# A change to a kernel

A Trainium2 kernel in raw Bass. Each change is traced through the code before it is run; then its result is given, and at the end why.

## The inputs

The reference program's inputs, by name, type and shape:

~~~text
x: float32 [32, 256, 256]
ctx_2048: float32 [32, 77, 512]
g_xattn: float32 [1]
g_ffn: float32 [1]
L0_xattn_w_qkv: float32 [768, 256]
L0_xattn_w_proj: float32 [256, 256]
L0_xattn_b_proj: float32 [256]
L0_ffn_router_gate: float32 [256, 8]
L0_ffn_gate_w: float32 [8, 256, 1024]
L0_ffn_up_w: float32 [8, 256, 1024]
L0_ffn_down_w: float32 [8, 1024, 256]
~~~

## The kernel

This version passes the check below. Parts that the changes do not touch are left out, as marked.

~~~python
import concourse.bass as bass
from concourse import mybir
from contextlib import ExitStack
F32, F16, BF16, I32, U16 = mybir.dt.float32, mybir.dt.float16, mybir.dt.bfloat16, mybir.dt.int32, mybir.dt.uint16
ALU = mybir.AluOpType
ACT = mybir.ActivationFunctionType
AX = mybir.AxisListType.X
B, N, C, NC = 32, 256, 256, 77
H, D = 16, 16
NK = NC + N
T = B * N
E, I, K = 8, 1024, 2
CAP = int(1.25 * ((T * K + E - 1) // E))
TS = 256
REGION = T + TS
NT = T * K // TS + E - 1
ROW = C + 4
WPIECE = 6 * 512
WS = 64.0
EPS = 1e-5
USES = [(3, "post", 0), (4, "post", 1), (5, "pre", 0), (6, "post", 2), (7, "post", 3), (8, "pre", 1),
        (9, "post", 4), (10, "pre", 2), (11, "pre", 3)]
PRE = sum(u[1] == "pre" for u in USES)
W_SLOTS = (1, 12, 13)
def uses_of(body):
    return [u for u in USES if (body >= 1 if u[1] == "post" else body < B - 1)]
def use(body, kind, k):
    if isinstance(body, int):
        before = sum(len(uses_of(b)) for b in range(-1, body))
        return before + [u[1:] for u in uses_of(body)].index((kind, k))
    return (body - 1) * len(USES) + len(uses_of(-1)) + len(uses_of(0)) + [u[1:] for u in USES].index((kind, k))
class At:
    def __init__(self, n, half, par):
        self.n, self.half, self.par = n, half, par
    def next(self):
        return At(self.n + 1, self.half + self.par, 1 - self.par)
    def prev(self):
        return At(self.n - 1, self.half - (1 - self.par), 1 - self.par)
def at(n):
    return At(n, n // 2, n % 2)
def settle(eng, waits_over):
    eng.sem_inc(waits_over, 1)
def wait(eng, sem, value):
    if isinstance(value, int) and value <= 0:
        return
    eng.wait_ge(sem, value)
def flamingo_block(nc, x, ctx_kT, ctx, g_xattn, g_ffn, wqkvT, wprojT, b_proj, router_w, gate_w, up_w, down_w, out):
    slots = nc.dram_tensor("slots", [E * REGION + TS, ROW], F32).ap()
    wsplit = nc.dram_tensor("wsplit", [E, 4, 128, WPIECE], F16).ap()
    q_turn = nc.dram_tensor("q_turn", [2, 8, D, 2, 2, 2 * N], F16).ap()
    k_turn = nc.dram_tensor("k_turn", [2, 8, D, 2, 2, 2 * NK], F16).ap()
    ctx_stack = ExitStack()
    with ctx_stack:
        def sb(name, shape, dt=F32):
            return ctx_stack.enter_context(nc.sbuf_tensor(name, shape, dt))
        def sem(name):
            return ctx_stack.enter_context(nc.semaphore(name))
        bank = [ctx_stack.enter_context(nc.psum_tensor(f"pair{i}", [128, 2, 512], F32)) for i in range(2)]
        ptx_ps = ctx_stack.enter_context(nc.psum_tensor("ptx_ps", [128, 512], F32))
        ptc_ps = ctx_stack.enter_context(nc.psum_tensor("ptc_ps", [128, 512], F32))
        o_ps = ctx_stack.enter_context(nc.psum_tensor("o_ps", [128, 512], F32))
        misc = ctx_stack.enter_context(nc.psum_tensor("misc", [128, 512], F32))
# ... lines 63 to 70 left out
        before = sb("before", [128, 8, 8])
# ... lines 72 to 94 left out
        ve2 = sb("ve2", [128, 2])
        rs1 = sb("rs1", [128, 2])
        rs2 = sb("rs2", [128, 2])
        xn = sb("xn", [128, 2, 256])
        xTh = sb("xTh", [128, 2, 256], F16)
        xTl = sb("xTl", [128, 2, 256], F16)
        qs = sb("qs", [128, 2, 2, N], F16)
        ks = sb("ks", [128, 2, 2, NK], F16)
        qst = sb("qst", [128, 2, 4, 2, N], F16)
        kst = sb("kst", [128, 2, 4, 2, NK], F16)
        vh = sb("vh", [128, 2, 3, H, D + 1], F16)
        vl = sb("vl", [128, 2, 3, H, D], F16)
        negmax = sb("negmax", [128, 2, 2])
        p = sb("p", [128, 2, 2, NK])
        p_high = p[:].bitcast(BF16)[:, :, :, 1:2 * NK:2]
        pl = sb("pl", [128, 2, 2, NK], F16)
        ptx = sb("ptx", [128, 2, 2, 2, 2, 128], U16)
        ptc = sb("ptc", [NC, 2, 2, 2, 128], U16)
        ident_b = sb("ident_b", [128, 128], BF16)
        ident_h = sb("ident_h", [128, 128], F16)
        rden = sb("rden", [128, 16])
        o = sb("o", [128, 2, 256])
        oTh = sb("oTh", [128, 2, 256], F16)
        oTl = sb("oTl", [128, 2, 256], F16)
        row = sb("row", [128, 2, 2, ROW])
        xn2T = sb("xn2T", [128, 2, 256])
        lmax = sb("lmax", [128, 2])
        lg = sb("lg", [128, 2, 8])
        ex = sb("ex", [128, 2, 8])
        esum = sb("esum", [128, 2])
        pr = sb("pr", [128, 2, 8])
        gt = sb("gt", [128, 2, 8, 8])
        eq = sb("eq", [128, 2, 8, 8])
        rank = sb("rank", [128, 2, 8])
        oh = sb("oh", [128, 2, 2, 8])
        ohp = sb("ohp", [128, 2, 2, 8])
        pg = sb("pg", [128, 2, 2])
        den = sb("den", [128, 2])
        gsel = sb("gsel", [128, 2, 2])
        sel = sb("sel", [128, 2, 8], F16)
        seen = sb("seen", [128, 8], F16)
# ... lines 136 to 197 left out
        s_dve = sem("dve_order")
# ... lines 199 to 216 left out
        turned, ptx_out, ptc_out = sem("probs_turned"), sem("ptx_out"), sem("ptc_out")
        pv_done, o_out = sem("pv_done"), sem("o_out")
        xn2t_ready, lg_ready, ex_ready, sel_ready, idx_ready = (
            sem("xn2t_ready"), sem("logits_ready"), sem("router_exp"), sem("sel_ready"), sem("idx_ready"))
# ... lines 221 to 232 left out
        def pre_use(b, k):
            return use(b.n - 1, "pre", k)
        def post_use(b, k):
            return use(b.n + 1, "post", k)
        def head_at(b, h, lag, heads, post, pre):
            n = h - lag
            if n < 0:
                return (b.prev(), n + H) if post else None
            if n >= H:
                return (b.next(), n - H) if pre else None
            return (b, n) if heads else None
        class Chain:
            def __init__(self, eng, s, after=None):
                self.eng, self.s, self.base, self.n, self.after = eng, s, 0, 0, after
            def __call__(self, ins):
                self.n += 1
                ins.then_inc(self.s, 1)
                self.eng.wait_ge(self.s, self.base + self.n)
                if self.after:
                    settle(self.eng, self.after)
            def rest(self):
                self.base, self.n = self.base + self.n, 0
        def batches(eng, body, chain=None):
            def part(*a):
                if chain:
                    chain.rest()
                body(*a)
            part(at(-1), False, False, True)
            part(at(0), True, False, True)
            part(at(1), True, True, True)
            part(at(2), True, True, True)
            if chain:
                chain.rest()
                start = chain.base
            with eng.Fori(1, (B - 2) // 2) as i:
                for j in (1, 2):
                    if chain:
                        chain.n = 0
                        chain.base = start + (i - 1) * (2 * chain.per) + (j - 1) * chain.per
                    body(At(2 * i + j, i + j // 2, j % 2), True, True, True)
                    if chain:
                        assert chain.n == chain.per, (chain.n, chain.per)
            if chain:
                chain.base, chain.n = start + (B - 4) * chain.per, 0
            part(at(B - 1), True, True, False)
            part(at(B), False, True, False)
        def tiles(eng, body, chain=None):
            def part(*a):
                if chain:
                    chain.rest()
                body(*a)
# ... lines 284 to 290 left out
            with eng.Fori(1, (NT - 1) // 2) as i:
                for j in (1, 2):
                    if chain:
                        chain.n = 0
                        chain.base = start + (i - 1) * (2 * chain.per) + (j - 1) * chain.per
                    body(At(2 * i + j, i + j // 2, j % 2))
                    if chain:
                        assert chain.n == chain.per, (chain.n, chain.per)
            if chain:
                chain.base, chain.n = start + (NT - 3) * chain.per, 0
            part(at(NT))
        block = ctx_stack.enter_context(nc.Block())
        @block.sync
        def _(sp):
            def load_batch(b):
                par = b.par
                wait(sp, xn_ready, b.n - 1)
                sp.dma_start(xb[:, par], x[bass.ds(b.n, 1)].rearrange("a (t p) c -> p (a t) c", p=128)).then_inc(s_x[par], 16)
                wait(sp, ctx_split, 2 * (b.n - 1))
                sp.dma_start(ckraw[:, par], ctx_kT[bass.ds(b.n, 1)].rearrange("a p c k -> p (a c) k")).then_inc(s_ck[par], 16)
                sp.dma_start(cvraw[:, par], ctx[bass.ds(b.n, 1), :, C:].rearrange("a k c -> k (a c)")).then_inc(s_cv[par], 16)
            def load_weights(b, e, q):
                wait(sp, w_split, 3 * (b.n - 1))
                for k, w in enumerate((gate_w, up_w)):
                    sp.dma_start(wst[:, b.par, k].rearrange("p (k c) -> p k c", k=2),
                                 w[bass.ds(e, 1), :, bass.ds(q * 256, 256)].rearrange("a (k p) c -> p (a k) c", p=128)
                                 ).then_inc(s_w[b.par], 16)
                sp.dma_start(wst[:, b.par, 2].rearrange("p (k c) -> p k c", k=2),
                             down_w[bass.ds(e, 1), bass.ds(q * 256, 256), :].rearrange("a (k p) c -> p (a k) c", p=128)
                             ).then_inc(s_w[b.par], 16)
            def stack(b):
                for step, turn_, made, stacks, saved, stacked in ((1, q_turn, qs, qst, q_saved, q_stacked),
# ... lines 323 to 327 left out
                    for s in (0, 1):
                        copies = turn_[b.par].rearrange("h d i j n -> (h d) i j n")
                        copies = copies[:, :, s] if step == 1 else copies[:, s]
                        sp.dma_start(copies, made[:, s].rearrange("p c n -> p (c n)").unsqueeze(1).to_broadcast(
                            [128, 2, 2 * (N if step == 1 else NK)])).then_inc(saved, 16)
                    wait(sp, pv_done, 16 * (b.n - 1))
                    settle(sp, sp_waits_over)
                    sp.wait_ge(saved, 32 * (b.n + 1))
                    sp.dma_start(stacks[:, b.par].rearrange("p a c n -> p a (c n)"),
                                 turn_[b.par].rearrange("(a h) d i j n -> (h d i j) a n", h=2)).then_inc(stacked[b.par], 16)
            def store_weights(b, e, q):
                sp.wait_ge(w_split, 3 * (b.n + 1))
                sp.dma_start(wsplit[bass.ds(e, 1), bass.ds(q, 1)].rearrange("a q p c -> p (a q c)"),
                             wout[:, b.par].rearrange("p s c -> p (s c)")).then_inc(s_wst[b.par], 16)
            def load_residual(b):
                wait(sp, s_xst[b.par], 16 * b.half)
                wait(sp, row_ready, b.n - 1)
                sp.dma_start(xr[:, b.par], x[bass.ds(b.n, 1)].rearrange("a (t p) c -> p (a t) c", p=128)).then_inc(s_xr[b.par], 16)
            def store_x1(b):
                sp.wait_ge(x1_ready, b.n + 1)
                sp.dma_start(out[bass.ds(b.n * N, N)].rearrange("(t p) c -> p t c", p=128), xr[:, b.par]).then_inc(s_xst[b.par], 16)
# ... lines 349 to 364 left out
            def step(b, q0, q2):
                load_batch(b.next().next())
                store_x1(b.prev())
                load_residual(b.next())
                stack(b.next())
                store_weights(b, *q0)
                load_weights(b.next().next(), *q2)
# ... lines 372 to 391 left out
            def load_tile(t):
                e = nc.values_load(tabs[0:1, 0, bass.ds(t.n, 1)], engines=(mybir.EngineType.SP,), min_val=0, max_val=E - 1,
                                   skip_runtime_bounds_check_because="the table is clipped")
                r0 = nc.values_load(tabs[0:1, 1, bass.ds(t.n, 1)], engines=(mybir.EngineType.SP,), min_val=0, max_val=E * REGION,
                                    skip_runtime_bounds_check_because="the table is clipped")
                new = nc.values_load(tabs[0:1, 2, bass.ds(t.n, 1)], engines=(mybir.EngineType.SP,), min_val=0, max_val=1,
                                     skip_runtime_bounds_check_because="it is a comparison's result")
                wait(sp, gf_ready, t.n - 1)
                sp.dma_start(xe[:, t.par], slots[bass.ds(r0, TS)].rearrange("(s p) c -> p s c", p=128)).then_inc(s_xe[t.par], 16)
                wait(sp, y_filled, t.n - 1)
                sp.dma_start(wb[:, t.par], wsplit[bass.ds(e, 1)].rearrange("a q p c -> p (a q) c"),
                             cond=new).then_inc(s_wl[t.par], 16)
# ... lines 404 to 413 left out
        def _(pool):
# ... lines 415 to 437 left out
            def body(b, heads, post, pre):
                nb, lb = b.next(), b.prev()
                for h in range(H):
                    if heads:
                        g = b.n * H + h
                        pool.wait_ge(expd, g + 1)
                        wait(pool, turned, g - 1)
                        pool.tensor_tensor(pl[:, h % 2], p[:, h % 2], p_high[:, h % 2], ALU.subtract).then_inc(plow, 1)
                    if pre and h == 0:
                        pool.wait_ge(ve1_ready, nb.n + 1)
                        pool.tensor_tensor(rs1[:], ve1[:], mhalf[:], ALU.pow).then_inc(rs1_ready, 1)
                    if pre and h in (2, 3):
                        if h == 2:
                            wait(pool, k_saved, 32 * nb.n)
                        else:
                            wait(pool, pv_done, 16 * (nb.n - 1))
                        src, high, low_, loaded, made = (
                            (ckraw[:, nb.par], ks[:, 0, :, 0:NC], ks[:, 1, :, 0:NC], s_ck, s_kh) if h == 2 else
                            (cvraw[:, nb.par].rearrange("p (h d) -> p h d", h=H), vh[0:NC, nb.par, 0, :, 0:D],
                             vl[0:NC, nb.par, 0], s_cv, s_vh))
                        pool.wait_ge(loaded[nb.par], 16 * (nb.half + 1))
                        settle(pool, pool_waits_over)
                        pool.tensor_copy(high, src).then_inc(made, 1)
                        pool.wait_ge(made, nb.n + 1)
                        pool.tensor_tensor(low_, src, high, ALU.subtract).then_inc(ctx_split, 1)
                    if post and h == 4:
                        pool.wait_ge(ve2_ready, lb.n + 1)
                        pool.tensor_tensor(rs2[:], ve2[:], mhalf[:], ALU.pow).then_inc(rs2_ready, 1)
                    if post and 11 <= h < 15:
                        c, t = (h - 11) // 2, (h - 11) % 2
                        pool.wait_ge(idx_ready, lb.n + 1)
                        settle(pool, pool_waits_over)
                        pool.indirect_dma_start(out=slots[:], out_offset=bass.IndirectOffsetOnAxis(ap=idx[:, lb.par, c, t:t + 1], axis=0),
                                                in_=row[:, lb.par, t], in_offset=None).then_inc(s_scat[lb.par], 16)
            batches(pool, body)
            pool.wait_ge(s_padi, 2)
            for e in range(E):
                for s in (0, 1):
                    pool.indirect_dma_start(out=slots[:], out_offset=bass.IndirectOffsetOnAxis(ap=padi[:, s, e:e + 1], axis=0),
                                            in_=padrow[:, s], in_offset=None).then_inc(s_pads, 16)
            pool.wait_ge(s_dummy, 32)
            for par in (0, 1):
                pool.wait_ge(s_xst[par], 16 * B // 2)
            def add_tile(t):
                pool.wait_ge(y_out, t.n + 1)
                wait(pool, s_add, 32 * t.n)
                settle(pool, pool_waits_over)
                for s in (0, 1):
                    pool.indirect_dma_start(out=out[:], out_offset=bass.IndirectOffsetOnAxis(ap=toki[:, t.par, s:s + 1], axis=0),
                                            in_=y[:, t.par, s], in_offset=None, compute_op=ALU.add).then_inc(s_add, 16)
# ... lines 488 to 493 left out
        def _(act):
# ... lines 495 to 497 left out
            def ctx_out(b, h):
                g = b.n * H + h
                act.wait_ge(turned, g + 1)
                wait(act, pv_done, g - 1)
                act.copy(ptc[:, h % 2].rearrange("p s t q -> p (s t q)"), ptc_ps[0:NC].bitcast(U16)[:, 0:512]).then_inc(ptc_out, 1)
            def body(b, heads, post, pre):
                nb, lb = b.next(), b.prev()
                for h in range(H):
                    if bh := head_at(b, h, 2, heads, post, pre):
                        ctx_out(*bh)
                    if heads:
                        g = b.n * H + h
                        act.wait_ge(maxed, g + 1)
                        wait(act, turned, g - 1)
                        for t in (0, 1):
                            last = act.activation(p[:, h % 2, t], bank[h % 2][:, t, 0:NK], ACT.Exp,
                                                  bias=negmax[:, h % 2, t:t + 1])
                        last.then_inc(expd, 1)
                    for slot, kind, k in USES:
                        if slot != h or not (post if kind == "post" else pre):
                            continue
                        if kind == "post" and k in (0, 2):
                            act.wait_ge(filled, post_use(lb, k) + 1)
                        if kind == "post" and k == 0:
                            act.copy(oTh[:].rearrange("p k t -> p (k t)"), misc[:]).then_inc(ot_hi, 1)
                        if kind == "post" and k == 2:
                            act.copy(xn2T[:].rearrange("p k t -> p (k t)"), misc[:]).then_inc(emptied, 1)
                        if kind == "post" and k == 3:
                            act.wait_ge(lg_ready, lb.n + 1)
                            act.activation(ex[:], lg[:], ACT.Exp).then_inc(ex_ready, 1)
                        if kind == "pre":
                            act.wait_ge(filled, pre_use(nb, k) + 1)
                            if k == 1:
                                wait(act, q_saved, 32 * nb.n)
                            if k == 2:
                                wait(act, k_saved, 32 * nb.n)
                            dst, src = (
                                (xTh[:].rearrange("p k t -> p (k t)"), misc[:]) if k == 0 else
                                (qs[:, 0].rearrange("p c t -> p (c t)"), misc[:]) if k == 1 else
                                (ks[:, 0, :, NC:NK], misc[:].rearrange("p (c t) -> p c t", c=2)) if k == 2 else
                                (vh[:, nb.par, 1:3, :, 0:D], misc[:].rearrange("p (t h d) -> p t h d", t=2, h=H)))
                            act.copy(dst, src).then_inc(pre_hi, 1)
                    if heads and h in W_SLOTS:
                        n = W_SLOTS.index(h)
                        if n == 0:
                            act.wait_ge(s_w[b.par], 48 * (b.half + 1))
                            wait(act, s_wst[b.par], 16 * b.half)
                        act.mul(wout[:, b.par, n], wst[:, b.par, n], WS).then_inc(w_high, 1)
            batches(act, body)
            def turned_high(t):
                act.wait_ge(et_filled, t.n + 1)
                act.copy(eTh[:, t.par].rearrange("p k t -> p (k t)"), misc[:]).then_inc(et_hi, 1)
            def high(t, c):
                u = t.n * 8 + c
                act.wait_ge(mult_done, u + 1)
                act.copy(hh[:, c % 4], h32[:, c % 2]).then_inc(hhi_done, 1)
# ... lines 554 to 572 left out
        def _(pe):
            def mm(out_, l, r, start, stop, **kw):
                return pe.matmul(out_, l, r, start=start, stop=stop, **kw)
            def three(dst, lh, ll, rh, rl):
                for n, (l, r) in enumerate(((lh, rh), (ll, rh), (lh, rl))):
                    for k in (0, 1):
                        last = mm(dst, l(k), r(k), n == 0 and k == 0, n == 2 and k == 1)
                return last
            def turn(src, width=128):
                for k in (0, 1):
                    for t in (0, 1):
                        last = pe.transpose(misc[:, k * 256 + t * 128:k * 256 + t * 128 + 128],
                                            src(t, k), ident[:])
                return last
            def scores(b, h):
                g = b.n * H + h
                wait(pe, expd, g - 1)
                c, pair, rows = h // 8, h % 8 // 2, slice(64 * (h % 2), 64 * (h % 2) + 64)
                for t in (0, 1):
                    last = mm(bank[h % 2][:, t, 0:NK], qst[rows, b.par, pair, c, t * 128:t * 128 + 128],
                              kst[rows, b.par, pair, c], True, True)
                last.then_inc(scored, 1)
            def turn_probs(b, h):
                g = b.n * H + h
                pe.wait_ge(plow, g + 1)
                wait(pe, ptx_out, g)
                wait(pe, ptc_out, g)
                for s, (src, i_, dt) in enumerate(((p_high, ident_b, BF16), (pl[:], ident_h, F16))):
                    cdst, xdst = ptc_ps[0:NC].bitcast(dt), ptx_ps[:].bitcast(dt)
                    for t in (0, 1):
                        pe.transpose(cdst[:, (s * 2 + t) * 128:(s * 2 + t) * 128 + 128], src[:, h % 2, t, 0:NC], i_[:])
                        for k in (0, 1):
                            at_ = ((s * 2 + k) * 2 + t) * 128
                            last = pe.transpose(xdst[:, at_:at_ + 128], src[:, h % 2, t, NC + k * 128:NC + k * 128 + 128], i_[:])
                last.then_inc(turned, 1)
            def values(b, h):
                g = b.n * H + h
                pe.wait_ge(ptx_out, g + 1)
                pe.wait_ge(ptc_out, g + 1)
                if h % 8 == 0:
                    wait(pe, o_out, 2 * b.n + h // 8)
                if h == 0:
                    pe.wait_ge(emptied, pre_use(b, 3) + 1)
                par = h % 2
                for t in (0, 1):
                    at_ = ((h % 8) * 2 + t) * 17
                    whole, plain = o_ps[:, at_:at_ + 17], o_ps[:, at_:at_ + 16]
                    for k in range(3):
                        n = NC if k == 0 else 128
                        hi, lo = ((ptc[:, par, s, t] if k == 0 else ptx[:, par, s, k - 1, t]).bitcast(dt)
                                  for s, dt in ((0, BF16), (1, F16)))
                        mm(whole, hi, vh[0:n, b.par, k, h], k == 0, False)
                        mm(plain, hi, vl[0:n, b.par, k, h], False, False)
                        last = mm(whole, lo, vh[0:n, b.par, k, h], False, k == 2)
                last.then_inc(pv_done, 1)
            def pre_step(b, k):
                wait(pe, emptied, pre_use(b, k))
                if k == 0:
                    pe.wait_ge(xn_ready, b.n + 1)
                    last = turn(lambda t, c: xn[:, t, c * 128:c * 128 + 128])
                elif k < 3:
                    w = wq if k == 1 else wk
                    for c in (0, 1):
                        last = three(misc[:, c * 256:c * 256 + 256],
                                     lambda kk: w[:, 0, kk, c * 128:c * 128 + 128],
                                     lambda kk: w[:, 1, kk, c * 128:c * 128 + 128],
                                     lambda kk: xTh[:, kk, :], lambda kk: xTl[:, kk, :])
                else:
                    for t in (0, 1):
                        last = three(misc[:, t * 256:t * 256 + 256],
                                     lambda kk: xTh[:, kk, t * 128:t * 128 + 128],
                                     lambda kk: xTl[:, kk, t * 128:t * 128 + 128],
                                     lambda kk: wv[:, 0, kk, :], lambda kk: wv[:, 1, kk, :])
                last.then_inc(filled, 1)
            def post_step(b, k):
                wait(pe, emptied, post_use(b, k))
                if k == 0:
                    pe.wait_ge(o_out, 2 * b.n + 2)
                    last = turn(lambda t, c: o[:, t, c * 128:c * 128 + 128])
                elif k == 1:
                    for t in (0, 1):
                        dst = misc[:, t * 256:t * 256 + 256]
                        for n, (l, s) in enumerate(((oTh, 0), (oTl, 0), (oTh, 1))):
                            for c in (0, 1):
                                mm(dst, l[:, c, t * 128:t * 128 + 128], wp[:, s, c, :], n == 0 and c == 0, False)
                        mm(dst, ones16[0:1, :], bp[:, 0, :], False, False)
                        last = mm(dst, ones16[0:1, :], bp[:, 1, :], False, True)
                elif k == 2:
                    pe.wait_ge(row_ready, b.n + 1)
                    last = turn(lambda t, c: row[:, b.par, t, c * 128:c * 128 + 128])
                elif k == 3:
                    for t in (0, 1):
                        for c in (0, 1):
                            last = mm(misc[:, t * 8:t * 8 + 8], xn2T[:, c, t * 128:t * 128 + 128], rout[:, c, :], c == 0, c == 1)
                else:
                    pe.wait_ge(sel_ready, b.n + 1)
                    mm(misc[:, 0:8], tri[:], sel[:, 0], True, False)
                    mm(misc[:, 0:8], ones16[:], seen[:], False, True)
                    mm(misc[:, 8:16], tri[:], sel[:, 1], True, False)
                    mm(misc[:, 8:16], ones16[:], seen[:], False, False)
                    last = mm(misc[:, 8:16], ones16[:], sel[:, 0], False, True)
                last.then_inc(filled, 1)
            pe.wait_ge(s_made, 1)
            pe.wait_ge(s_pmade, 2)
            def body(b, heads, post, pre):
                nb, lb = b.next(), b.prev()
                for h in range(H):
                    if bh := head_at(b, h, -1, heads, post, pre):
                        if h + 1 == H:
                            pe.wait_ge(q_stacked[nb.par], 16 * (nb.half + 1))
                            pe.wait_ge(k_stacked[nb.par], 16 * (nb.half + 1))
                            pe.wait_ge(ctx_split, 2 * (nb.n + 1))
                        scores(*bh)
                    for slot, kind, k in USES:
                        if slot == h and kind == "post" and post:
                            post_step(lb, k)
                        if slot == h and kind == "pre" and pre:
                            pre_step(nb, k)
                    if bh := head_at(b, h, 2, heads, post, False):
                        values(*bh)
                    if bh := head_at(b, h, 1, heads, post, False):
                        turn_probs(*bh)
            batches(pe, body)
            pe.wait_ge(s_cnt_in, 1)
            mm(misc[:, 0:8], ones16[:], seen[:], True, True).then_inc(s_cnt, 1)
            pe.wait_ge(idx_ready, B)
            for i in range(4):
                last = pe.transpose(o_ps[:, i * 128:i * 128 + 128], gall[:, i * 16:i * 16 + 16, :].rearrange("p t e -> p (t e)"), ident[:])
            last.then_inc(s_gt, 1)
            def summed(n):
                pe.wait_ge(s_cnt_in, n + 2)
                mm(ptx_ps[:, 0:1], same_expert[:], count[:], True, True).then_inc(s_count, 1)
            with pe.Fori(0, 30) as i:
                summed(i)
            summed(30)
            with pe.Fori(0, 14) as i:
                summed(i + 31)
            pe.wait_ge(s_limin, 1)
            mm(ptx_ps[:, 8:24], ones32[0:8, :], diag[:].rearrange("p a e -> p (a e)"), True, True).then_inc(s_lim, 1)
            def turn_tile(t):
                pe.wait_ge(s_xe[t.par], 16 * (t.half + 1))
                wait(pe, et_lo, t.n)
                turn(lambda s, c: xe[:, t.par, s, c * 128:c * 128 + 128]).then_inc(et_filled, 1)
            def weights(t, part, low, c, k=0):
                off = (low * 3 + part) * 512
                if part < 2:
                    off += k * 256 + (c % 2) * 128
                    return wb[:, t.par, c // 2, off:off + 128]
                off += (c % 2) * 256
                return wb[:, t.par, c // 2, off:off + 256]
            def gate_up(t, c):
                u = t.n * 8 + c
                wait(pe, mult_done, u - 3)
                for part in (0, 1):
                    last = three(bank[c % 4 // 2][:, c % 2, part * TS:part * TS + TS],
                                 lambda k: weights(t, part, 0, c, k), lambda k: weights(t, part, 1, c, k),
                                 lambda k: eTh[:, t.par, k, :], lambda k: eTl[:, t.par, k, :])
                last.then_inc(gu_filled, 1)
            y_ps = (ptc_ps, o_ps)
            def down(t, c):
                u = t.n * 8 + c
# ... lines 734 to 737 left out
                for s in (0, 1):
                    rows = slice(s * 128, s * 128 + 128)
                    dst = y_ps[t.par][:, s * 256:s * 256 + 256]
                    mm(dst, hh[:, c % 4, rows], weights(t, 2, 0, c), c == 0 and s == 0, False, skip_group_check=True)
                    mm(dst, hl[:, c % 4, rows], weights(t, 2, 0, c), False, False, skip_group_check=True)
                    last = mm(dst, hh[:, c % 4, rows], weights(t, 2, 1, c), False, c == 7, skip_group_check=True)
                if c == 7:
                    last.then_inc(y_filled, 1)
            def tile(t):
# ... lines 747 to 752 left out
                for c in range(8):
                    if not last:
                        if c == 0:
                            pe.wait_ge(et_lo, t.n + 1)
                            pe.wait_ge(s_wl[t.par], 16 * (t.half + 1))
                        gate_up(t, c)
                    if c < 2 and not zero:
# ... lines 760 to 766 left out
        def _(dve):
            link = Chain(dve, s_dve)
            bc = lambda a, n, shape: a.unsqueeze(n).to_broadcast(shape)
            dve.wait_ge(s_pmade, 2)
            link(dve.tensor_copy(ident_b[:], ident[:]))
# ... lines 772 to 787 left out
            link(dve.tensor_scalar(wraw[:, :, 0:256], wraw[:, :, 0:256], D ** -0.5, None, ALU.mult))
            for w, src in ((wq, wraw[:, :, 0:256]), (wk, wraw[:, :, 256:512]), (wv, wraw[:, :, 512:768]), (wp, praw[:])):
                link(dve.tensor_copy(w[:, 0], src))
                link(dve.tensor_tensor(w[:, 1], src, w[:, 0], ALU.subtract))
            link(dve.tensor_copy(bp[:, 0], braw[:]))
            dve.tensor_tensor(bp[:, 1], braw[:], bp[:, 0], ALU.subtract).then_inc(s_made, 1)
            dve.wait_ge(s_tanh, 2)
            link(dve.tensor_scalar(bitf[:], tgf[:], 1.0 / (WS * WS), None, ALU.mult))
            link(dve.tensor_copy(tgf[:], bitf[:]))
            def norm_stats(src, mv, ve, ready):
                for t in (0, 1):
                    link(dve.bn_stats(stats[:, t], src[:, t]))
                    settle(dve, dve_waits_over)
                for t in (0, 1):
                    link(dve.bn_aggr(mv[:, t], stats[:, t]))
                    settle(dve, dve_waits_over)
                dve.tensor_scalar(ve[:], mv[:, :, 1], EPS, None, ALU.add).then_inc(ready, 1)
            def ptx_evac(b, h):
                g = b.n * H + h
                dve.wait_ge(turned, g + 1)
                wait(dve, pv_done, g - 1)
                dve.tensor_copy(ptx[:, h % 2].rearrange("p s k t q -> p (s k t q)"), ptx_ps[:].bitcast(U16)).then_inc(ptx_out, 1)
            def row_max(b, h):
                g = b.n * H + h
                dve.wait_ge(scored, g + 1)
                wait(dve, expd, g - 1)
                dve.tensor_reduce(negmax[:, h % 2], bank[h % 2][:, :, 0:NK], AX, ALU.max, negate=True).then_inc(maxed, 1)
            def o_evac(b, half):
                dve.wait_ge(pv_done, b.n * H + 8 * half + 8)
                src = o_ps[:, 0:272].rearrange("p (u d) -> p u d", d=17)
                link(dve.reciprocal(rden[:].unsqueeze(2), src[:, :, 16:17]))
                dst = o[:].rearrange("p t (h d) -> p h t d", h=H)[:, 8 * half:8 * half + 8]
                dve.tensor_tensor(dst, src[:, :, 0:16].rearrange("p (h t) d -> p h t d", t=2),
                                  bc(rden[:].rearrange("p (h t) -> p h t", t=2), 3, [128, 8, 2, 16]), ALU.mult).then_inc(o_out, 1)
            def low(b, k):
                dve.wait_ge(pre_hi, b.n * PRE + k + 1)
                pair = misc[:].rearrange("p (c t) -> p c t", c=2)
                lo, src, hi = (
                    (xTl[:], pair, xTh[:]) if k == 0 else
                    (qs[:, 1], pair, qs[:, 0]) if k == 1 else
                    (ks[:, 1, :, NC:NK], pair, ks[:, 0, :, NC:NK]) if k == 2 else
                    (vl[:, b.par, 1:3], misc[:].rearrange("p (t h d) -> p t h d", t=2, h=H), vh[:, b.par, 1:3, :, 0:D]))
                dve.tensor_tensor(lo, src, hi, ALU.subtract).then_inc(emptied, 1)
            def route(b):
                par = b.par
                dve.wait_ge(ex_ready, b.n + 1)
                link(dve.tensor_reduce(esum[:], ex[:], AX, ALU.add))
                link(dve.reciprocal(esum[:], esum[:]))
                link(dve.tensor_tensor(pr[:], ex[:], bc(esum[:], 2, [128, 2, 8]), ALU.mult))
                mine, other = bc(pr[:], 3, [128, 2, 8, 8]), bc(pr[:], 2, [128, 2, 8, 8])
                dve.tensor_tensor(gt[:], other, mine, ALU.is_gt)
                link(dve.tensor_tensor(eq[:], other, mine, ALU.is_equal))
                link(dve.tensor_tensor(eq[:], eq[:], bc(before[:], 1, [128, 2, 8, 8]), ALU.mult))
                link(dve.tensor_tensor(gt[:], gt[:], eq[:], ALU.add))
                link(dve.tensor_reduce(rank[:], gt[:], AX, ALU.add))
                for c in (0, 1):
                    dve.tensor_scalar(oh[:, c], rank[:], float(c), None, ALU.is_equal)
                link(dve.tensor_scalar(sel[:], rank[:], 1.0, None, ALU.is_le))
                dve.tensor_tensor(ohp[:, 0], oh[:, 0], pr[:], ALU.mult).then_inc(sel_ready, 1)
                link(dve.tensor_tensor(ohp[:, 1], oh[:, 1], pr[:], ALU.mult))
            def gates_of(b):
                par = b.par
                link(dve.tensor_reduce(pg[:], ohp[:], AX, ALU.add))
                link(dve.tensor_tensor(den[:], pg[:, 0], pg[:, 1], ALU.add))
                link(dve.tensor_scalar(den[:], den[:], 1e-9, None, ALU.add))
                link(dve.reciprocal(den[:], den[:]))
                link(dve.tensor_tensor(gsel[:], pg[:], bc(den[:], 1, [128, 2, 2]), ALU.mult))
                dve.tensor_copy(row[:, par, :, C + 1:C + 3].rearrange("p t c -> p c t"), gsel[:])
                link(dve.tensor_tensor(ohp[:, 0], ohp[:, 0], ohp[:, 1], ALU.add))
                link(dve.tensor_tensor(gall[:, bass.ds(2 * b.n, 2)], ohp[:, 0], bc(den[:], 2, [128, 2, 8]), ALU.mult))
                link(dve.tensor_tensor(ohp[:, 1], oh[:, 0], bc(iota8[:], 1, [128, 2, 8]), ALU.mult))
                link(dve.tensor_reduce(row[:, par, :, C + 3:C + 4].rearrange("p t a -> p (t a)"), ohp[:, 1], AX, ALU.add))
                link(dve.tensor_copy(row[:, par, :, C], tok_of[:]))
                dve.tensor_copy(idx[:, b.par], idxf[:]).then_inc(idx_ready, 1)
                link(dve.tensor_scalar(tok_of[:], tok_of[:], float(N), None, ALU.add))
            def place(b):
                dve.wait_ge(filled, post_use(b, 4) + 1)
                link(dve.tensor_tensor(pos[:], misc[:, 0:16].rearrange("p (t e) -> p t e", t=2), bc(region_at[:], 1, [128, 2, 8]), ALU.add))
                link(dve.tensor_tensor(seen[:], seen[:], sel[:, 0], ALU.add))
                link(dve.tensor_tensor(seen[:], seen[:], sel[:, 1], ALU.add))
                for c in (0, 1):
                    link(dve.tensor_tensor(ohq[:, c], oh[:, c], pos[:], ALU.mult))
                link(dve.tensor_reduce(idxf[:], ohq[:], AX, ALU.add))
            def body(b, heads, post, pre):
                nb, lb = b.next(), b.prev()
                for h in range(H):
                    if post and h == 2:
                        o_evac(lb, 1)
                    if heads and h == 10:
                        o_evac(b, 0)
                    if bh := head_at(b, h, 2, heads, post, False):
                        ptx_evac(*bh)
                    if bh := head_at(b, h, -1, heads, False, pre):
                        row_max(*bh)
                    if pre and h == 0:
                        dve.wait_ge(s_x[nb.par], 16 * (nb.half + 1))
                        norm_stats(xb[:, nb.par], mv1, ve1, ve1_ready)
                    if pre and h == 2:
                        dve.wait_ge(rs1_ready, nb.n + 1)
                        for t in (0, 1):
                            last = dve.tensor_scalar(xn[:, t], xb[:, nb.par, t], mv1[:, t, 0:1], rs1[:, t:t + 1], ALU.subtract, ALU.mult)
                        last.then_inc(xn_ready, 1)
                    if post and h == 5:
                        dve.wait_ge(rs2_ready, lb.n + 1)
                        wait(dve, s_scat[lb.par], 64 * lb.half)
                        for t in (0, 1):
                            last = dve.tensor_scalar(row[:, lb.par, t, 0:C], xr[:, lb.par, t], mv2[:, t, 0:1], rs2[:, t:t + 1], ALU.subtract, ALU.mult)
                        last.then_inc(row_ready, 1)
                    if post and h == 8:
                        route(lb)
                    if post and h == 10:
                        gates_of(lb)
                    for slot, kind, k in USES:
                        if slot != h or not (post if kind == "post" else pre):
                            continue
                        if kind == "pre":
                            low(nb, k)
                        elif k == 0:
                            dve.wait_ge(ot_hi, lb.n + 1)
                            dve.tensor_tensor(oTl[:].rearrange("p k t -> p (k t)"), misc[:], oTh[:].rearrange("p k t -> p (k t)"),
                                              ALU.subtract).then_inc(emptied, 1)
                        elif k == 1:
                            dve.wait_ge(filled, post_use(lb, 1) + 1)
                            dve.wait_ge(s_xr[lb.par], 16 * (lb.half + 1))
                            xrow = xr[:, lb.par].rearrange("p t c -> p (t c)")
                            dve.scalar_tensor_tensor(xrow, misc[:], tgx[:, 0:1], xrow, ALU.mult, ALU.add).then_inc(x1_ready, 1)
                            dve.wait_ge(x1_ready, lb.n + 1)
                            dve.sem_inc(emptied, 1)
                            norm_stats(xr[:, lb.par], mv2, ve2, ve2_ready)
                        elif k == 3:
                            dve.wait_ge(filled, post_use(lb, 3) + 1)
                            mlg = misc[:, 0:16].rearrange("p (t e) -> p t e", t=2)
                            link(dve.tensor_reduce(lmax[:], mlg, AX, ALU.max))
                            dve.tensor_tensor(lg[:], mlg, bc(lmax[:], 2, [128, 2, 8]), ALU.subtract).then_inc(lg_ready, 1)
                            dve.wait_ge(lg_ready, lb.n + 1)
                            dve.sem_inc(emptied, 1)
                        elif k == 4:
                            place(lb)
                            dve.sem_inc(emptied, 1)
                    if heads and h in W_SLOTS:
                        n = W_SLOTS.index(h)
                        dve.wait_ge(w_high, 3 * b.n + n + 1)
                        dve.scalar_tensor_tensor(wout[:, b.par, 3 + n], wst[:, b.par, n], WS, wout[:, b.par, n],
                                                 ALU.mult, ALU.subtract).then_inc(w_split, 1)
            link.per = 37
            batches(dve, body, link)
            link.rest()
            dve.sem_inc(s_cnt_in, 1)
            dve.wait_ge(s_cnt, 1)
            link(dve.tensor_copy(cnt[:], misc[:, 0:8]))
            for s in (0, 1):
                link(dve.tensor_tensor(padf[:, s], cnt[:], region_at[:], ALU.add))
                link(dve.tensor_scalar(padf[:, s], padf[:, s], slot_num[:, s:s + 1], None, ALU.add))
                dve.tensor_copy(padi[:, s], padf[:, s]).then_inc(s_padi, 1)
            link(dve.tensor_scalar(nti[:], cnt[:], float(TS - 1), None, ALU.add))
            link(dve.tensor_scalar(nti[:], nti[:], TS.bit_length() - 1, None, ALU.logical_shift_right))
            link(dve.tensor_copy(ntf[:], nti[:]))
            link(dve.tensor_tensor_scan(tend[:], ones32[:, 0:8], ntf[:], 0.0, ALU.mult, ALU.add))
            shape = [128, NT + 1, 8]
            link(dve.tensor_tensor(tcmp[:], bc(tnum[:], 2, shape), bc(tend[:], 1, shape), ALU.is_ge))
            link(dve.tensor_tensor(tcmp2[:], tcmp[:], bc(ntf[:], 1, shape), ALU.mult))
            link(dve.tensor_reduce(texp[:], tcmp[:], AX, ALU.add))
            link(dve.tensor_reduce(tbase[:], tcmp2[:], AX, ALU.add))
            link(dve.tensor_tensor(tbase[:], tnum[:], tbase[:], ALU.subtract))
            link(dve.tensor_scalar(tbase[:], tbase[:], float(TS), None, ALU.mult))
# ... lines 953 to 959 left out
            dve.wait_ge(s_gt, 1)
            link(dve.tensor_copy(gT[:], o_ps[:]))
            link(dve.memset(thr[:], 0))
            link(dve.memset(bit[:], 1 << 29))
# ... lines 964 to 999 left out
            link(dve.tensor_copy(lim[:].rearrange("p a e -> p (a e)"), ptx_ps[:, 8:24]))
            link(dve.tensor_tensor(tcmp[:], bc(texp[:], 2, shape), bc(iota8[:], 1, shape), ALU.is_equal))
            for a, dst in ((0, thr_t), (1, cut_t)):
                link(dve.tensor_tensor(tcmp2[:], tcmp[:], bc(lim[:, a], 1, shape), ALU.mult))
                link(dve.tensor_reduce(dst[:], tcmp2[:], AX, ALU.add))
            dve.sem_inc(s_limits_ok, 1)
            link.rest()
            def turned_low(t):
                dve.wait_ge(et_hi, t.n + 1)
                dve.tensor_tensor(eTl[:, t.par].rearrange("p k t -> p (k t)"), misc[:], eTh[:, t.par].rearrange("p k t -> p (k t)"),
                                  ALU.subtract).then_inc(et_lo, 1)
            def low_h(t, c):
                dve.wait_ge(hhi_done, t.n * 8 + c + 1)
                dve.tensor_tensor(hl[:, c % 4], h32[:, c % 2], hh[:, c % 4], ALU.subtract).then_inc(hlo_done, 1)
            def y_evac(t):
                dve.wait_ge(y_filled, t.n + 1)
                for s in (0, 1):
                    last = dve.tensor_scalar(y[:, t.par, s], y_ps[t.par][:, s * 256:s * 256 + 256], gf[:, t.par, s:s + 1], None, ALU.mult)
                last.then_inc(y_out, 1)
            y_ps = (ptc_ps, o_ps)
            def gates(t):
                par = t.par
# ... lines 1022 to 1037 left out
            def tile(t):
# ... lines 1039 to 1043 left out
                for c in range(8):
# ... lines 1045 to 1057 left out
                    if c == 4 and not last:
                        turned_low(t.next())
            link.per = 9
            tiles(dve, tile, link)
def kernel(x, ctx_2048, g_xattn, g_ffn, L0_xattn_w_qkv, L0_xattn_w_proj, L0_xattn_b_proj,
# ... lines 1063 to 1074 left out
    arrays = {n: np.ascontiguousarray(a) for n, a in arrays.items()}
    nc = bacc.Bacc("TRN2", target_bir_lowering=False, num_devices=1)
    args = [nc.dram_tensor(n, a.shape, mybir.dt.from_np(a.dtype), kind="ExternalInput").ap() for n, a in arrays.items()]
    out = nc.dram_tensor("out", (T + TS, C), F32, kind="ExternalOutput").ap()
# ... lines 1079 to 1082 left out
~~~

## The check

Each version is built for the chip and then run in the instruction-level simulator with its race detector on. The run must end, and the outputs must be finite and agree with the reference within bounds. A version can fail by a data race, a semaphore race, a deadlock, NaN or inf, wrong values, a read of memory that it has not written, or a refusal by the build. The simulator fills memory that was never written with NaN and refuses most reads of bytes that still belong to an earlier tile. The race detector takes semaphore waits and drains, with what follows from them, as order. Queue order serves between TensorE's matmuls and transposes, except in the row-tile case below; on another engine it does not order a compute instruction's write after an earlier compute instruction's read, whatever the distance. It also counts as data races, when nothing orders them, two engines on one PSUM bank and 32-partition quadrant, reads included; two matmuls from different row tiles of one tiling mode into one bank and quadrant; and two Pool instructions in which different Q7 cores both read or both write the same 16 partitions, the cores being counted from each operand's start partition. A wait on an engine's compute instruction covers its earlier compute instructions. Most reads of SBUF or PSUM bytes last written under another tensor's name are refused, padding included.

## Change 1, to the kernel above

~~~diff
--- before.py
+++ after.py
@@ -18,8 +18,8 @@
 WPIECE = 6 * 512
 WS = 64.0
 EPS = 1e-5
-USES = [(3, "post", 0), (4, "post", 1), (5, "pre", 0), (6, "post", 2), (7, "post", 3), (8, "pre", 1),
-        (9, "post", 4), (10, "pre", 2), (11, "pre", 3)]
+USES = [(3, "pre", 0), (4, "post", 0), (5, "post", 1), (6, "pre", 1), (7, "post", 2), (8, "post", 3),
+        (9, "pre", 2), (10, "post", 4), (11, "pre", 3)]
 PRE = sum(u[1] == "pre" for u in USES)
 W_SLOTS = (1, 12, 13)
 def uses_of(body):
@@ -460,11 +460,11 @@
                         pool.tensor_copy(high, src).then_inc(made, 1)
                         pool.wait_ge(made, nb.n + 1)
                         pool.tensor_tensor(low_, src, high, ALU.subtract).then_inc(ctx_split, 1)
-                    if post and h == 4:
+                    if post and h == 5:
                         pool.wait_ge(ve2_ready, lb.n + 1)
                         pool.tensor_tensor(rs2[:], ve2[:], mhalf[:], ALU.pow).then_inc(rs2_ready, 1)
-                    if post and 11 <= h < 15:
-                        c, t = (h - 11) // 2, (h - 11) % 2
+                    if post and h >= 12:
+                        c, t = (h - 12) // 2, h % 2
                         pool.wait_ge(idx_ready, lb.n + 1)
                         settle(pool, pool_waits_over)
                         pool.indirect_dma_start(out=slots[:], out_offset=bass.IndirectOffsetOnAxis(ap=idx[:, lb.par, c, t:t + 1], axis=0),
@@ -688,7 +688,7 @@
                             post_step(lb, k)
                         if slot == h and kind == "pre" and pre:
                             pre_step(nb, k)
-                    if bh := head_at(b, h, 2, heads, post, False):
+                    if bh := head_at(b, h, 3, heads, post, False):
                         values(*bh)
                     if bh := head_at(b, h, 1, heads, post, False):
                         turn_probs(*bh)
@@ -812,11 +812,11 @@
                 dve.wait_ge(scored, g + 1)
                 wait(dve, expd, g - 1)
                 dve.tensor_reduce(negmax[:, h % 2], bank[h % 2][:, :, 0:NK], AX, ALU.max, negate=True).then_inc(maxed, 1)
-            def o_evac(b, half):
-                dve.wait_ge(pv_done, b.n * H + 8 * half + 8)
+            def o_evac(b, g):
+                dve.wait_ge(pv_done, b.n * H + 8 * g + 8)
                 src = o_ps[:, 0:272].rearrange("p (u d) -> p u d", d=17)
                 link(dve.reciprocal(rden[:].unsqueeze(2), src[:, :, 16:17]))
-                dst = o[:].rearrange("p t (h d) -> p h t d", h=H)[:, 8 * half:8 * half + 8]
+                dst = o[:].rearrange("p t (h d) -> p h t d", h=H)[:, 8 * g:8 * g + 8]
                 dve.tensor_tensor(dst, src[:, :, 0:16].rearrange("p (h t) d -> p h t d", t=2),
                                   bc(rden[:].rearrange("p (h t) -> p h t", t=2), 3, [128, 8, 2, 16]), ALU.mult).then_inc(o_out, 1)
             def low(b, k):
@@ -871,9 +871,9 @@
             def body(b, heads, post, pre):
                 nb, lb = b.next(), b.prev()
                 for h in range(H):
-                    if post and h == 2:
+                    if post and h == 3:
                         o_evac(lb, 1)
-                    if heads and h == 10:
+                    if heads and h == 11:
                         o_evac(b, 0)
                     if bh := head_at(b, h, 2, heads, post, False):
                         ptx_evac(*bh)
@@ -887,15 +887,15 @@
                         for t in (0, 1):
                             last = dve.tensor_scalar(xn[:, t], xb[:, nb.par, t], mv1[:, t, 0:1], rs1[:, t:t + 1], ALU.subtract, ALU.mult)
                         last.then_inc(xn_ready, 1)
-                    if post and h == 5:
+                    if post and h == 6:
                         dve.wait_ge(rs2_ready, lb.n + 1)
                         wait(dve, s_scat[lb.par], 64 * lb.half)
                         for t in (0, 1):
                             last = dve.tensor_scalar(row[:, lb.par, t, 0:C], xr[:, lb.par, t], mv2[:, t, 0:1], rs2[:, t:t + 1], ALU.subtract, ALU.mult)
                         last.then_inc(row_ready, 1)
-                    if post and h == 8:
+                    if post and h == 9:
                         route(lb)
-                    if post and h == 10:
+                    if post and h == 11:
                         gates_of(lb)
                     for slot, kind, k in USES:
                         if slot != h or not (post if kind == "post" else pre):
~~~

### Trace

1. The hunks, in order.
- `USES`: the uses of the PSUM bank `misc` get a new order: pre0 at h=3, post0 at 4, post1 at 5, pre1 at 6, post2 at 7, post3 at 8, pre2 at 9, post4 at 10, pre3 at 11. This touches the counts of `filled` and `emptied`.
- Pool: `rs2` moves from h=4 to h=5 (`ve2_ready`, `rs2_ready`). The four scatters move from h=11..14 to h=12..15 (`idx`, `row`, `s_scat`).
- PE: `values` goes from lag 2 to lag 3 (`ptx`, `ptc`, `o_ps`, `pv_done`, `o_out`).
- `o_evac`: the parameter `half` is renamed `g`.
- DVE: `o_evac` moves to h=3 and h=11, the `row` norm to h=6, `route` to h=9, `gates_of` to h=11.

2. Counts. `use()` is computed from `USES`: four pre and five post as before, the k order within each kind kept. Every use still increments `filled` once and `emptied` once, in slot order. No `link` call is added or removed, so `link.per = 37` holds. The rename is consistent in both lines. In the scatter, `(h - 12) // 2, h % 2` gives (0,0), (0,1), (1,0), (1,1) for h=12..15, the same four pairs.

3. Lag 3 at the ends. Body at(0) has post False, so `values` runs heads 0..12 at h=3..15. Body at(1) runs heads 13, 14, 15 of batch 0 at h=0..2. Body at(32) has heads False and post True, and runs heads 13..15 of batch 31. Every head is covered once, and `pv_done` ends at 512.

4. Does lag 3 close a cycle with the copies? Let G be the global step. PE at G issues `values(G-3)`, then `turn_probs(G-1)`. DVE at G runs `ptx_evac(G-2)`, which waits `turned >= G-1` and `pv_done >= G-3`.
- `turned >= G-1` needs `turn_probs(G-2)`, PE step G-1.
- `pv_done >= G-3` needs `values(G-4)`, now PE step G-1, issued before that turn.
- `turn_probs(G-1)` waits `ptx_out >= G-1`, that is `ptx_evac(G-2)` at DVE step G, which rests on PE step G-1 only.
- `values(G-3)` waits `ptx_out >= G-2`, DVE step G-1.
`ctx_out` on ACT has the same two waits. All edges point backwards. The overwrite of `ptx[:, h % 2]` for head g stays behind the read by `values(g-2)` through `wait(dve, pv_done, g - 1)`.

5. `o_ps`. `o_evac(lb, 1)` at DVE h=3 waits `pv_done >= 16*lb.n+16`, given by `values(lb, 15)` at PE h=2. `values(b, 0)` at PE h=3 waits `o_out >= 2*b.n`, given by that evacuation, first in DVE h=3. `o_evac(b, 0)` at DVE h=11 needs `values(b, 7)`, PE h=10; `values(b, 8)` at PE h=11 waits `o_out >= 2*b.n+1`. Before it at PE h=11 stands `pre_step(nb, 3)`, which waits for `place` at DVE h=10, earlier than `o_evac`. The write of `o` by `o_evac(b, 0)` follows the read by post0 (PE h=4) through `pv_done`. Both halves are closed.

6. The post chain, for lb. post0 at PE h=4 needs `o_out >= 2*lb.n+2` (DVE h=3) and the `emptied` of pre0 (DVE `low` at h=3). post1 at h=5: DVE runs `norm_stats` and raises `ve2_ready`; Pool h=5 raises `rs2_ready`; DVE h=6 writes `row`; post2 at PE h=7 waits `row_ready`. Is Pool h=5 blocked? It first waits `expd >= g+1` for head 5; ACT h=5 needs `maxed` from DVE h=4 and `turned` for head 3 from PE h=4. None of these waits on DVE h=6. post3 at h=8 raises `lg_ready` and `ex_ready`; `route` at DVE h=9 raises `sel_ready`; post4 at PE h=10; `place` at DVE h=10 writes `idxf`; `gates_of` at h=11 copies it into `idx`; scatters from h=12. Each producer precedes its consumer.

7. One order inside DVE changes. Before, `route` ran at h=8 and `low(nb, 1)` followed it. Now `route` at h=9 is followed by `low(nb, 2)`. The unlinked `oh` writes are covered by the next `link`. `gates_of` reads `ohp` after the last `link` of `route`, and `idxf` after the last `link` of `place`. The write of `row[..., C+1:C+3]` comes after `wait(dve, s_scat[lb.par], 64 * lb.half)` at h=6, which held the DVE sequencer, and before `idx_ready`. That wait refers to scatters of batch lb-2, issued two bodies earlier, so h=15 is early enough.

8. The pre chain. pre0 at PE h=3 waits `xn_ready >= nb.n+1`, DVE h=2, which waits `rs1_ready` from Pool h=0. pre1 at h=6 reads `xTh`/`xTl` after `wait(pe, emptied, pre_use(b, 1))`, which counts post1 and so includes pre0's `low`. In body at(-1) the pre uses are 0..3 directly. The rewrite of `xTh` at the next pre0 waits `filled`, after pre3's matmuls in TensorE order. `xn` is rewritten at DVE h=2 of the next body, after `low(nb, 0)` waited `pre_hi`.

9. `vh`/`vl` of parity nb.par, last read by `values(lb, 15)`. That read moves to PE h=2. Pool h=3 writes the context part after `wait(pool, pv_done, 16 * (nb.n - 1))` = 16·b.n, exactly `values(lb, 15)` complete. Can Pool waiting here block PE? PE h=2 `values` needs DVE h=1, and `plow` for head 1 comes from Pool h=1. At Pool h=3, `pl` of head 3 is written before the wait. No cycle. ACT pre3 at h=11 writes `vh[:, nb.par, 1:3]` after `filled`, later on PE than h=2.

10. SP. `step` runs `store_x1(b.prev())`, waiting `x1_ready` from DVE h=5, then `stack(b.next())`, which must see `qs` (pre1, h=6) and `ks` (pre2, h=9). The waits at the head of `stack` are left out; the tuple shows only `step` values 1 and another, presumably passed to `pre_use`, and no number tied to the old slots is printed. PE h=15 waits `q_stacked`/`k_stacked`; both sources are finished by DVE h=9, earlier than before. `wait(sp, pv_done, 16 * (b.n - 1))` is met at PE h=2. Pool h=2 and ACT h=6, h=9 wait `q_saved`/`k_saved >= 32*nb.n`, saves of the previous body. `load_batch` waits `xn_ready` and `ctx_split` of batch b, already given.

11. PSUM pairs. `misc` stays serialised by `filled`, `pre_hi`/`ot_hi` and `emptied`, since each use waits for the previous one by count. After the loop, the transposes into `o_ps` wait `idx_ready >= B`, raised at DVE h=11 of body at(32), after `o_evac` at h=3; the later `link` waits cover that read. The final `mm` into `misc` waits `s_cnt_in`, after `place`'s links.

12. Weighing. No new operand, shape or memory appears; the change is a one-step shift of a schedule whose waits are computed. No cycle and no unordered access was found. The riskiest access is `ptx_evac`/`ctx_out` overwriting the two-deep `ptx`/`ptc` while the later `values` reads them, closed by `wait(dve, pv_done, g - 1)` and `wait(act, pv_done, g - 1)`. The unprinted waits of `stack` remain the residual risk. The forecast is a pass.

Verdict before the run: it passes the check (chance of passing: 85 in 100).

### Result

The version passed the check.

## Why change 1 passed

A near version failed with a data race:

~~~text
PsumBankConflict: PSUM bank conflict (core 0): DVE READ(o_ps) and the earlier PE WRITE(o_ps) both use PSUM bank 6, partitions 0-31, and nothing orders them: the earlier instruction is PE instruction #230 and engine DVE is only synchronized with PE instructions through #204.
Prior Instruction I-2841 :  PE Matmult out=[dt.float32@o_ps_set+153:[[512, 128], [1, 17]]] in=[dt.float16@vh_set+68:[[1632, 77], [1, 17]], dt.float16@ptc_set+384:[[1024, 77], [1, 128]]] start_tensor_calc=False stop_tensor_calc=False tile_size=(128, 128) tile_position=(0, 0) 
[cut]
~~~

From that version to this one (the hunks that bear on the fault; 3 others are left out):

~~~diff
--- before.py
+++ after.py
@@ -610,6 +610,6 @@
                 pe.wait_ge(ptx_out, g + 1)
                 pe.wait_ge(ptc_out, g + 1)
-                if h % 4 == 0:
-                    wait(pe, o_out, 4 * b.n + h // 4 - 1)
+                if h % 8 == 0:
+                    wait(pe, o_out, 2 * b.n + h // 8)
                 if h == 0:
                     pe.wait_ge(emptied, pre_use(b, 3) + 1)
@@ -814,10 +814,10 @@
                 dve.tensor_reduce(negmax[:, h % 2], bank[h % 2][:, :, 0:NK], AX, ALU.max, negate=True).then_inc(maxed, 1)
             def o_evac(b, g):
-                dve.wait_ge(pv_done, b.n * H + 4 * g + 4)
-                src = o_ps[:, g % 2 * 136:g % 2 * 136 + 136].rearrange("p (u d) -> p u d", d=17)
+                dve.wait_ge(pv_done, b.n * H + 8 * g + 8)
+                src = o_ps[:, 0:272].rearrange("p (u d) -> p u d", d=17)
                 link(dve.reciprocal(rden[:].unsqueeze(2), src[:, :, 16:17]))
-                dst = o[:].rearrange("p t (h d) -> p h t d", h=H)[:, 4 * g:4 * g + 4]
+                dst = o[:].rearrange("p t (h d) -> p h t d", h=H)[:, 8 * g:8 * g + 8]
                 dve.tensor_tensor(dst, src[:, :, 0:16].rearrange("p (h t) d -> p h t d", t=2),
-                                  bc(rden[:].rearrange("p (h t) -> p h t", t=2), 3, [128, 4, 2, 16]), ALU.mult).then_inc(o_out, 1)
+                                  bc(rden[:].rearrange("p (h t) -> p h t", t=2), 3, [128, 8, 2, 16]), ALU.mult).then_inc(o_out, 1)
             def low(b, k):
                 dve.wait_ge(pre_hi, b.n * PRE + k + 1)
@@ -873,7 +873,7 @@
                 for h in range(H):
                     if post and h == 3:
-                        o_evac(lb, 3)
-                    if heads and h in (7, 11, 15):
-                        o_evac(b, h // 4 - 1)
+                        o_evac(lb, 1)
+                    if heads and h == 11:
+                        o_evac(b, 0)
                     if bh := head_at(b, h, 2, heads, post, False):
                         ptx_evac(*bh)
~~~

The change moves `values` and the post chain one step later and three pre uses earlier, and `use()` recomputes the `misc` counts from `USES`. The most exposed place is `o_ps`, one PSUM bank that `values` writes on PE and `o_evac` reads on DVE. The two take the whole bank in turns. `o_evac` reads after `dve.wait_ge(pv_done, b.n * H + 8 * g + 8)`. PE writes head 0 or 8 only after `wait(pe, o_out, 2 * b.n + h // 8)`, which that evacuation raises. With lag 3, head 15 finishes at PE h=2 and head 7 at h=10, so the evacuations at h=3 and h=11 close no cycle.

The near version ping-ponged two 136-column halves of the bank with `wait(pe, o_out, 4 * b.n + h // 4 - 1)`. For batch 0, head 4, that value is 0, so no wait is issued. The message's write at `o_ps_set+153` is (4·2+1)·17, head 4 with t=1, likely of batch 0. It ran beside DVE's read of columns 0 to 135, which was ordered only after `pv_done >= 4`.

The rule comes from the message and from the Trainium skill, "PSUM — Partial Sum Buffer": two engines on one bank and quadrant collide even at disjoint columns. The passing wait has no `- 1`. Behaviour on a chip is not run.

The trace in hindsight. Step 5 decided it: both `o_out` waits in `values` against the two moved evacuations. Step 7 describes the order around `route` correctly, but "One order inside DVE changes" is false as a count: pre0's `low` also moves ahead of post0, from h=5 to h=3. Step 12's "one-step shift" is inexact for the same reason: pre0, pre1 and pre2 move earlier, from h=5, 8 and 10 to h=3, 6 and 9. Step 10 rested on the left-out head of `stack` and guessed "presumably passed to `pre_use`"; the pass settles that doubt for the simulator.

To carry over. When a schedule shift moves a PE writer or a DVE reader of one PSUM bank, check that each waits for the other over the whole bank and quadrant, not per column range, and evaluate the wait value at the first batch, where it can fall to 0.
